# A change to a kernel

A Trainium2 kernel in raw Bass. Each change is traced through the code before it is run; then its result is given, and at the end why.

## The inputs

From the reference program:

~~~python
kernel_name = 'mk_gnn_preln_d4_gnn_r8_a6dd3f'
~~~

The reference program's inputs, by name, type and shape:

~~~text
x: float32 [6250, 64]
src: int32 [200000]
dst: int32 [200000]
edge_attr_16: float32 [200000, 16]
edge_attr_32: float32 [200000, 32]
L0_gnn_W_msg: float32 [2, 144, 128]
L0_gnn_b_msg: float32 [2, 128]
L0_gnn_W_ih: float32 [2, 192, 128]
L0_gnn_W_hh: float32 [2, 192, 64]
L0_gnn_b_ih: float32 [2, 192]
L0_gnn_b_hh: float32 [2, 192]
L1_gnn_W1: float32 [64, 128]
L1_gnn_b1: float32 [128]
L1_gnn_W2: float32 [128, 64]
L1_gnn_b2: float32 [64]
L2_gnn_W_l: float32 [64, 64]
L2_gnn_b_l: float32 [64]
L2_gnn_W_r: float32 [64, 64]
L2_gnn_W_e: float32 [16, 64]
L2_gnn_b_e: float32 [64]
L3_gnn_W1: float32 [64, 160]
L3_gnn_b1: float32 [64]
L3_gnn_W2: float32 [64, 64]
L3_gnn_b2: float32 [64]
L3_gnn_w_ih: float32 [192, 64]
L3_gnn_w_hh: float32 [192, 64]
L3_gnn_b_ih: float32 [192]
L3_gnn_b_hh: float32 [192]
~~~

## The kernel

This version passes the check below. Parts that the changes do not touch are left out, as marked.

~~~python
import concourse.bass as bass
from concourse import mybir
from contextlib import ExitStack
P = 128
N = 6250
E = 200000
H = 64
F16, F32 = 16, 32
NT = -(-N // P)
TB = 4
NB = -(-NT // TB)
NTP = NB * TB
CH = -(-E // P)
CHE = CH + 12
CHP = 13 * P
PAD_DST = 8191
GC = 6
TH = 3
GMAX = (CH + GC) * 171 >> 10
NG = -(-CH // GC)
RING = 8
AHEAD = 4
DEEP = 4
PAD_C = NG * GC
NV = NG - 1 + NT
VW = 316
VB = VW // 4 - 1
GL = NG + 3
FAR = 4096.0
SC = 6
SMAX = -(-(CH + 1) // (2 * SC))
RAW = 2 * 2 * SC
RBG = 4
RBLK = RBG * RAW
RBMAX = -(-SMAX // RBG)
EPS = 1e-5
DW = 8
WT = P // DW
NW = NT * WT
WL = 16
WK = 7
WP = NW // WK
WC = NT * DW
GW = 3
GF = 4
GS = GF + 2
WARM = 16
NTQ = (NT + 3) // 4
CHB = CH + 5
DENSE = 4
ONES_F = 0x42600000
SHIFTED_F = 0x42000000
GWMAX = -(-(CH + GW) // GW)
TC = NT * P
E16W = F16 + 1
HX = H + 2 + E16W
SCALE = 8.0
BIG_BITS = 0x40404040
# ... lines 59 to 65 left out
ALU = mybir.AluOpType
ACT = mybir.ActivationFunctionType
AX = mybir.AxisListType.X
ds = bass.ds
def gnn(nc, D, out):
    with ExitStack() as ctx:
        def sb(name, shape, dt=f32):
            return ctx.enter_context(nc.sbuf_tensor(name, shape, dt))
        def ps(name, shape):
            return ctx.enter_context(nc.psum_tensor(name, shape, f32))
        def sem(name):
            return ctx.enter_context(nc.semaphore(name))
# ... lines 78 to 80 left out
        def part(width):
            used[0] += width
            assert used[0] <= CHE * E16W
            return arena[:, used[0] - width:used[0]]
        def part3(n, f):
            return part(n * f).rearrange("p (n f) -> p n f", f=f)
# ... lines 87 to 107 left out
        rcnt = sb("rcnt", [P, NTP])
        has = sb("has", [P, NTP])
        src_i = sb("src_i", [P, CHP], i32)
        dst_s = sb("dst_s", [P, CHP], i16)
# ... lines 112 to 120 left out
        pcol_i = sb("pcol_i", [P, 1], i32)
        pcol = sb("pcol", [P, 1])
        tbase = sb("tbase", [P, NTP])
        ident = sb("ident", [P, P])
        ident_h = sb("ident_h", [P, P], bf16)
        ones_c = sb("ones_c", [P, 1])
        zrow_h = sb("zrow_h", [1, WC], bf16)
        W = {k: sb("sb_" + k, list(a.shape)) for k, a in D.items() if k[0] == "w"}
# ... lines 129 to 137 left out
        VR = 4
# ... lines 139 to 167 left out
        def build_part(width):
            bp[0] += width
            assert bp[0] <= CHE * E16W
            return arena[:, bp[0] - width:bp[0]]
# ... lines 172 to 178 left out
        HI = GW * WC // 4
# ... lines 180 to 205 left out
        def late_part(width):
            lp[0] += width
            assert lp[0] <= 2 * CHP
            return late[:, lp[0] - width:lp[0]]
        def late_part3(n, f):
            return late_part(n * f).rearrange("p (n f) -> p n f", f=f)
        def parts3(a):
            return a.bitcast(bf16).rearrange("p (n f) -> p n f", f=3 * H)
# ... lines 214 to 217 left out
        def edge_part(width):
            edge_used[0] += width
            assert edge_used[0] <= 3 * CHP
            return scr[:, edge_used[0] - width:edge_used[0]]
        grow = edge_part(RING * GC * H).rearrange("p (r n f) -> p r n f", r=RING, f=H)
        msg_w = auxT_w[:, 0:DEEP * GC * 3 * H]
        msg = msg_w.rearrange("p (q n k f) -> p q n k f", q=DEEP, k=3, f=H)
        msg_h = msg_w.bitcast(bf16).rearrange("p (q n k f w) -> p q n k f w", q=DEEP, k=3, f=H, w=2)[:, :, :, :, :, 1]
        net_used = [0]
        def net_part():
            net_used[0] += DEEP * GC * P // 2
            assert net_used[0] <= TC
            return arena[:, net_used[0] - DEEP * GC * P // 2:net_used[0]]
        masks = net_part().bitcast(bf16).rearrange("p (q d j) -> p q d j", q=DEEP, j=GC)
        onehotT = net_part().bitcast(bf16).rearrange("p (q e) -> p q e", q=DEEP)
        dst_rows = net_part().bitcast(bf16).rearrange("p (q e) -> p q e", q=DEEP)
        e32t = net_part()[0:2 * F32, :].rearrange("p (q e) -> p q e", q=DEEP)
        drel = sb("drel", [P, 4, GC], i16)
        gath_w = late_part(GC * 3 * H // 2)
        gath = parts3(gath_w)
        qblk = gath_w[:, 0:TB * H].rearrange("p (n f) -> p n f", f=H)
        qsp = hsp[1]
        hstage = late_part3(TB, HX)
        hT = late_part(TB * P)[0:HX, :]
        uT_odd = aT
        hT_odd = late[0:HX, 0:TB * P]
        rz = late_part3(TB, 2 * H)
        rest0 = late_part3(TB, H)
        rest1 = late_part3(TB, H)
        ps_front = ps("ps_front", [P, 3, 512])
        ps_back = ps("ps_back", [P, 3, 512])
        ps_zz = ps_front[:, 0:2, :]
        ps_t = ps_front[:, 2, :]
        ps_a = ps_back[:, 0, :]
        ps_m = ps_back[:, 1, :]
        ps_acc = ps_back[:, 2, :]
        ps_z = [ps_zz[:, 0, :], ps_zz[:, 1, :]]
        ps_g_odd = ps_zz[:, :, :].rearrange("p b (c f) -> p (b c) f", f=256)
        ps_g = ps("ps_g", [P, TB, 256])
        ps_d = ps_g[:, :, :].rearrange("p (b c) f -> p b (c f)", b=2)
        ps_pq = ps_acc[:, :].rearrange("p (n f) -> p n f", f=2 * H)
        edge_z = [z[:, :, 0:2 * 3 * H].rearrange("p b (c k f) -> p b c k f", c=2, k=3) for z in (ps_front, ps_back)]
        bank_w = [ps_z[0], ps_z[1], ps_t, ps_a]
        bank_c = [ps_t, ps_a, ps_m]
        table = nc.dram_tensor("table", (NT * P, 3 * H), bf16).ap()
        ptable = nc.dram_tensor("ptable", (NT * P, H), f32).ap()
        a_dram = nc.dram_tensor("a_dram", (NT, P, TC // 4), f32).ap()
        low_dram = nc.dram_tensor("low_dram", (CHP * P,), bf16).ap()
        s_x = sem("s_x")
        s_load = sem("s_load")
        s_cst = sem("s_cst")
        s_cum = sem("s_cum")
        s_rel = sem("s_rel")
        s_relf = sem("s_relf")
        s_ones = sem("s_ones")
        s_cumd = sem("s_cumd")
        s_mm = sem("s_mm")
        s_dst = sem("s_dst")
        s_edge = sem("s_edge")
        s_zero = sem("s_zero")
        s_bnd = sem("s_bnd")
        s_bndf = sem("s_bndf")
        s_tab = sem("s_tab")
        s_wsem = sem("s_wsem")
        s_keys = sem("s_keys")
        s_woh = [sem(f"s_woh{i}") for i in range(GS)]
        s_win = sem("s_win")
        s_winf = [sem(f"s_winf{i}") for i in range(GF)]
        s_at = [sem("s_at0"), sem("s_at1")]
        s_ast = [sem("s_ast0"), sem("s_ast1")]
        s_atf = [sem("s_atf0"), sem("s_atf1")]
        s_build = sem("s_build")
        s_al = [sem(f"s_al{j}") for j in range(4)]
        s_alf = [sem(f"s_alf{j}") for j in range(4)]
        s_or = sem("s_or")
        s_d = sem("s_d")
        s_df = sem("s_df")
        s_sp1 = sem("s_sp1")
        s_sp2 = sem("s_sp2")
        s_hsp = sem("s_hsp")
        s_flag1 = sem("s_flag1")
        s_flag = sem("s_flag")
        s_v = sem("s_v")
        s_pool = sem("s_pool")
        s_sq = sem("s_sq")
        s_sqd = sem("s_sqd")
        s_oh = sem("s_oh")
        s_ohT = sem("s_ohT")
        s_seg = [sem(f"s_seg{b}") for b in range(TH)]
        s_e16 = sem("s_e16")
# ... lines 308 to 322 left out
        s_accf = sem("s_accf")
        s_et = [sem(f"s_et{q}") for q in range(DEEP)]
        s_db = [sem(f"s_db{q}") for q in range(DEEP)]
        s_sg = sem("s_sg")
        s_done = sem("s_done")
# ... lines 328 to 363 left out
        def upper(a):
            return a.bitcast(bf16).rearrange("p n (f w) -> p n f w", w=2)[:, :, :, 1]
        def bc(ap2, n):
            return ap2.unsqueeze(2).broadcast_to([ap2.shape[0], ap2.shape[1], n])
        def first_chunk(eng, lo, g, size=GC, last=CH + GC - 1):
            return nc.s_assert_within(eng.snap(lo + g * size), 0, last, skip_runtime_bounds_check_because=
                                      "the last group starts at or below this chunk")
        def visits(eng, block, first, last):
            lim = [(0, PAD_C), (0, PAD_C), (0, NT - 1), (0, NT - 1), (1, NG), (0, PAD_C)]
            _, vals = nc.values_load_multi_w_load_instructions(
                visit_tab[0:1, ds(block, 1), first:last, :].rearrange("o b a w -> o (b a w)"), engines=[eng.engine],
                min_val=0, max_val=PAD_C, skip_runtime_bounds_check_because="groups, chunks and tiles of the visits")
            vals = [nc.s_assert_within(r, *lim[first + k // 4], skip_runtime_bounds_check_because="the counts bound it")
                    for k, r in enumerate(vals)]
            return [vals[m::4] for m in range(4)]
        def all_visits(eng, first, last, visit):
            for n, regs in enumerate(visits(eng, 0, first, last)):
                visit(n, n, *regs)
            with eng.Fori(1, NV // 4 - 1) as i:
                for m, regs in enumerate(visits(eng, i, first, last)):
                    visit(None, m, *regs)
            for n0 in (NV // 4 * 4 - 4, NV // 4 * 4):
                for m, regs in enumerate(visits(eng, n0 // 4, first, last)):
                    if n0 + m < NV:
                        visit(n0 + m, m, *regs)
        def load_runs(eng, words, lims):
            _, vals = nc.values_load_multi_w_load_instructions(
                words, engines=[eng.engine], min_val=0, max_val=CH,
                skip_runtime_bounds_check_because="chunk numbers and counts")
            return [nc.s_assert_within(r, 0, lims[k // (len(vals) // len(lims))],
                                       skip_runtime_bounds_check_because="the search bounds it")
                    for k, r in enumerate(vals)]
        def load_range(eng, t, which=(0, 1)):
            lim = [(0, CH - 1), (1, GMAX), (0, NT * GMAX), (1, SMAX), (1, RBMAX), (1, RBG), (0, CH - 1), (1, RBMAX)]
            k0, k1 = which[0], which[-1] + 1
            _, vals = nc.values_load_multi_w_load_instructions(
                tile_tab[0:1, ds(t, 1), k0:k1].rearrange("o w a -> o (w a)"), engines=[eng.engine],
                min_val=0, max_val=NT * GMAX, skip_runtime_bounds_check_because="chunk numbers and counts")
            return [nc.s_assert_within(vals[k - k0], *lim[k], skip_runtime_bounds_check_because="the search bounds it")
                    for k in which]
# ... lines 404 to 408 left out
        SPLIT = [(0, 13), (13, 26), (26, 39), (39, NT)]
        PT_B = 8
        PT_SPLIT = [(0, PT_B * TB), (PT_B * TB, NT)]
        block = ctx.enter_context(nc.Block())
        @block.sync
        def _(sp):
# ... lines 415 to 422 left out
            def store(t, b):
                sp.wait_ge(s_at[b], 1)
                sp.sem_inc(s_at[b], -1)
                sp.dma_start(a_dram[ds(t, 1), :, :].rearrange("o p c -> p (o c)"), amat_w[b]).then_inc(s_ast[b], 16)
            def stored(b):
                sp.wait_ge(s_ast[b], 16)
                sp.sem_inc(s_ast[b], -16)
                sp.sem_inc(s_atf[b], 1)
# ... lines 431 to 439 left out
            def load_tile(t, b):
                sp.wait_ge(s_alf[b], 1)
                sp.sem_inc(s_alf[b], -1)
                sp.dma_start(amat_w[b], a_dram[ds(t, 1), :, :].rearrange("o p c -> p (o c)")).then_inc(s_al[b], 16)
            def dense():
                with sp.Fori(0, NT // 4) as i:
                    for b in range(4):
                        load_tile(i * 4 + b, b)
                load_tile(NT - 1, 0)
            def write_table(k):
                sp.dma_start(table.rearrange("(t p) f -> p t f", p=P), hsp[k % 2][:, :, :]).then_inc(s_tw, 16)
                sp.wait_ge(s_tw, 16)
                sp.sem_inc(s_tw, -16)
                sp.sem_inc(s_twd, 1)
# ... lines 454 to 478 left out
            def group(g, r, landed):
                if isinstance(g, int) and not AHEAD <= g < NG - RING + AHEAD:
                    pass
                else:
                    done = sp.value_load(group_tab[0:1, ds(g - AHEAD, 1)], min_val=1, max_val=NV)
                    sp.wait_ge(s_done, done)
                    sp.sem_inc(s_free, 1)
                sp.wait_ge(s_row[r], landed)
                sp.sem_inc(s_land, 1)
# ... lines 488 to 500 left out
        def _(pool):
# ... lines 502 to 524 left out
            pool.memset(zrow_h[:, :], 0.0)
            pool.memset(ones_c[:, :], 1.0).then_inc(s_ones, 1)
            pool.memset(flag[:, :], 0)
            pool.memset(aux[:, :, :], 0.0)
# ... lines 529 to 532 left out
            def residues(pair):
                for b, c in pair:
                    features = e16a[:, ds(c, SC), :]
                    pool.wait_ge(s_e3f, 1)
                    pool.sem_inc(s_e3f, -1)
                    pool.tensor_tensor(eparts[:, b, 1, :, :], features, upper(features), ALU.subtract).then_inc(s_pool, 1)
                for b, c in pair:
                    pool.wait_ge(s_pool, 1)
                    pool.sem_inc(s_pool, -1)
                    pool.tensor_tensor(eparts[:, b, 2, :, :], eparts[:, b, 1, :, :], eparts_h[:, b, 1, :, :],
                                       ALU.subtract).then_inc(s_e3, 1)
            with pool.Fori(0, NV // 4) as i:
                four = [(m, c) for m, (c,) in enumerate(visits(pool, i, 0, 1))]
                residues(four[0:2])
                residues(four[2:4])
            residues([(m, c) for m, (c,) in enumerate(visits(pool, NV // 4, 0, 1))][0:NV % 4])
            pool.wait_ge(s_last, 1)
            pool.sem_inc(s_last, -1)
# ... lines 551 to 575 left out
            def after(ins):
                ins.then_inc(s_pool, 1)
                pool.wait_ge(s_pool, 1)
                pool.sem_inc(s_pool, -1)
            def split_block(parts, n):
                pool.wait_ge(s_hb, 1)
                pool.sem_inc(s_hb, -1)
                r0, r1 = rest0[:, 0:n, :], rest1[:, 0:n, :]
                after(pool.tensor_copy(r0, qblk[:, 0:n, :]))
                pool.sem_inc(s_qf, 1)
                after(pool.tensor_copy(parts[:, :, 0:H], r0))
                after(pool.tensor_tensor(r1, r0, parts[:, :, 0:H], ALU.subtract))
                after(pool.tensor_copy(parts[:, :, H:2 * H], r1))
                after(pool.tensor_tensor(r0, r1, parts[:, :, H:2 * H], ALU.subtract))
                after(pool.tensor_copy(parts[:, :, 2 * H:3 * H], r0))
            def split_blocks(k):
                to = hsp[(k + 1) % 2]
                with pool.Fori(0, NB - 1) as b:
                    split_block(to[:, ds(b * TB, TB), :], TB)
                t = (NB - 1) * TB
                split_block(to[:, t:NT, :], NT - t)
                pool.sem_inc(s_hsp, 1)
                if k < 4:
                    pool.sem_inc(s_hrdy, 1)
# ... lines 600 to 614 left out
        def _(act):
            def norm():
                act.wait_ge(s_sq, 1)
                act.sem_inc(s_sq, -1)
                act.activation(pair[:, :, 0:H], pair[:, :, H:], ACT.Square).then_inc(s_sqd, 1)
                act.wait_ge(s_sq, 1)
                act.sem_inc(s_sq, -1)
                act.activation(rstd[:, :], rstd[:, :], ACT.Sqrt).then_inc(s_sqd, 1)
            def copy_uT(to=uT):
                act.wait_ge(s_tp, 1)
                act.sem_inc(s_tp, -1)
                act.sem_inc(s_stgf, 1)
                act.copy(to[:, :], ps_t[:, :]).then_inc(s_uT, 1)
            def copy_hT(to=hT):
                act.copy(to[:, :], ps_m[0:HX, :]).then_inc(s_hT, 1)
            def gates(g):
                act.wait_ge(s_gt, 1)
                act.sem_inc(s_gt, -1)
                act.wait_ge(s_rzf, 1)
                act.sem_inc(s_rzf, -1)
                act.activation(rz[:, :, :], g[:, :, H:3 * H], ACT.Sigmoid).then_inc(s_rz, 1)
                act.wait_ge(s_cd, 1)
                act.sem_inc(s_cd, -1)
                act.activation(cand[:, :, :], cand[:, :, :], ACT.Tanh).then_inc(s_th, 1)
            def gru():
                act.preload_act_table(ACT.Sigmoid)
                def turned(odd):
                    copy_uT(uT_odd if odd else uT)
                    copy_hT(hT_odd if odd else hT)
                def block(odd, more=True):
                    gates(ps_g_odd if odd else ps_g)
                    if more:
                        turned(odd)
                turned(False)
                turned(True)
                with act.Fori(0, NB // 2 - 1):
                    block(False)
                    block(True)
                block(False)
                block(True, False)
                block(False, False)
            def split(parts, rows, rest, scale=1.0):
                for i in range(len(SPLIT)):
                    t0, t1 = SPLIT[i]
                    if i == 0:
                        act.wait_ge(s_sp1, 1)
                        act.sem_inc(s_sp1, -1)
                    act.activation(parts[:, t0:t1, 0:H], rows[:, t0:t1, :], ACT.Copy, scale=scale).then_inc(s_sp2, 1)
                for p in (1, 2):
                    for t0, t1 in SPLIT:
# ... lines 665 to 672 left out
            def relative(c, t, m):
                act.wait_ge(s_relf, 1)
                act.sem_inc(s_relf, -1)
                act.activation(drel[:, m, :], dst_s[:, ds(c, GC)], ACT.Identity, bias=tbase[:, ds(t, 1)]).then_inc(s_rel, 1)
            def features(n, m, c, c2, t2):
                act.wait_ge(s_e1f, 1)
                act.sem_inc(s_e1f, -1)
                act.copy(eparts[:, m, 0, :, :], e16a[:, ds(c, SC), :]).then_inc(s_e1, 1)
                if n is None or n + 2 < NV:
                    relative(c2, t2, (m + 2) % 4)
            t1 = act.value_load(visit_tab[0:1, 0:1, 3, 3:4].rearrange("o b w -> o (b w)"), min_val=0, max_val=NT - 1)
# ... lines 684 to 696 left out
            def all_keys(t, b):
                return act.activation(keys[:, b * CHP:(b + 1) * CHP, :], bc(lokey, 2), ACT.Identity,
                                      bias=neg_base[:, t:t + 1])
            def tile_keys(before, b):
                lo, n = load_range(act, before, (6, 7))
                with act.Fori(0, n) as g:
                    c = first_chunk(act, lo, g, RBG * 2 * SC, CH - 1)
                    act.activation(keys[:, ds(c + b * CHP, RBG * 2 * SC), :], bc(lokey[:, ds(c, RBG * 2 * SC)], 2),
                                   ACT.Identity, bias=neg_base[:, ds(before + 1, 1)])
                act.drain().then_inc(s_keys, 1)
            def build_tile(b):
                act.wait_ge(s_atf[b], 1)
                act.sem_inc(s_atf[b], -1)
                for w in range(WT):
                    act.wait_ge(s_win, 1)
                    act.sem_inc(s_win, -1)
                    act.sem_inc(s_woh[w % GF], 1)
                    act.activation(amat[b][:, :, w * DW:(w + 1) * DW],
                                   bank_w[w % GF][:, 0:WC].rearrange("p (s d) -> p s d", d=DW), ACT.Copy,
                                   scale=1.0 / SCALE, saturate=False).then_inc(s_winf[w % GF], 1)
                act.drain().then_inc(s_at[b], 1)
            act.wait_ge(s_build, 1)
# ... lines 719 to 739 left out
            def product(op):
                act.wait_ge(s_a, 1)
                act.sem_inc(s_a, -1)
                op().then_inc(s_aT, 1)
            def root():
                act.preload_act_table(ACT.Sqrt)
                act.wait_ge(s_sq, 1)
                act.sem_inc(s_sq, -1)
                act.activation(rstd4[:, :], rstd4[:, :], ACT.Sqrt).then_inc(s_sqd, 1)
# ... lines 749 to 751 left out
            gates(ps_g)
            act.sem_inc(s_gtf, 1)
            with act.Fori(1, NB):
                copy_uT()
                copy_hT()
                root()
                act.preload_act_table(ACT.Sigmoid)
                gates(ps_g)
                act.sem_inc(s_gtf, 1)
            root()
            with act.Fori(0, NB):
                copy_uT()
                product(lambda: act.activation(aT[:, :], ps_a[:, :], ACT.Relu, bias=W["w_b1c"][:, 0:1]))
            act.preload_act_table(ACT.Sqrt)
            with act.Fori(0, NB):
                root()
            def late_hT():
                act.wait_ge(s_tp, 1)
                act.sem_inc(s_tp, -1)
                copy_hT()
            def mean_block(after):
                copy_uT()
                product(lambda: act.copy(aT[0:H, :], ps_a[0:H, :]))
                after()
                root()
            mean_block(lambda: None)
            with act.Fori(1, NB):
                mean_block(late_hT)
            late_hT()
            def edge_rows(c, m):
                act.dma_start(dst_rows[:, m, :], low_dram[ds(c * P, GC * P)].partition_broadcast(P)).then_inc(s_db[m], 16)
                act.dma_start(e32t[:, m, :], D["e32g"][ds(c * (P * F32), GC * P * F32)].rearrange(
                    "(k e) -> k e", k=2 * F32)).then_inc(s_et[m], 16)
            def visit(n, m, c):
                act.wait_ge(s_y, 1)
                act.sem_inc(s_y, -1)
                act.activation(msg[:, m, :, 0, :], msg[:, m, :, 2, :], ACT.Relu).then_inc(s_r1, 1)
                if n is None or n + DEEP < NV:
                    edge_rows(c, m)
            for m, (c,) in enumerate(visits(act, 0, 0, 1)):
                edge_rows(c, m)
            all_visits(act, 5, 6, visit)
            gru()
        @block.tensor
        def _(pe):
            def zero_acc(stop):
                return pe.matmul(ps_acc[:, 0:3 * H], zrow_h[0:1, 0:P], zrow_h[0:1, 0:3 * H], start=not stop, stop=stop)
            def spread(k):
                total = pe.value_load(tile_tab[0:1, NT:NT + 1, 2], min_val=0, max_val=NT * GMAX)
                first = pe.snap(total * k * big)
                with pe.Fori(0, NT) as t:
                    (ng,) = load_range(pe, t, (1,))
                    before = pe.value_load(tile_tab[0:1, ds(t, 1), 2:3].rearrange("o w a -> o (w a)"), min_val=0, max_val=NT * GMAX)
                    pe.wait_ge(s_accf, 1)
                    pe.sem_inc(s_accf, -1)
                    zero_acc(False)
                    def add(g):
                        landed = pe.snap((first + before + g + 1) * 16)
                        for b in range(TH):
                            pe.wait_ge(s_oh, 1)
                            pe.sem_inc(s_oh, -1)
                            for j in (2 * b, 2 * b + 1):
                                pe.wait_ge(s_g[j], landed)
                                m = pe.matmul(ps_acc[:, 0:3 * H], onehot[:, j, :], gath[:, j, :], start=False, stop=False)
                            m.then_inc(s_seg[b], 1)
                            pe.drain().then_inc(s_gf[b], 1)
                    with pe.Fori(0, ng) as g:
                        add(g)
                    zero_acc(True).then_inc(s_acc, 1)
            def edge_net():
                def new(t, m):
                    z = (ps_front, ps_back)[m % 2]
                    pe.wait_ge(s_ohT, 1)
                    pe.sem_inc(s_ohT, -1)
                    for j in range(GC):
                        pe.matmul(z[:, j // 2, j % 2 * 3 * H:(j % 2 + 1) * 3 * H], onehotT[:, m, j * P:(j + 1) * P],
                                  qsp[:, ds(t, 1), :], start=j % 2 == 0, stop=False)
                    for b in range(TH):
                        last = pe.matmul(edge_z[m % 2][:, b, :, 0, :], e32t[:, m, b * P:(b + 1) * P],
                                         W["w_e3"][:, :].rearrange("p (c f) -> p c f", f=H), start=False, stop=True)
                    last.then_inc(s_z, 1)
                def seg(m):
                    pe.wait_ge(s_rl, 1)
                    pe.sem_inc(s_rl, -1)
                    for j in range(GC):
                        last = pe.matmul(ps_d[:, m % 2, 0:3 * H], masks[:, m, :, j], msg_h[:, m, j, :, :],
                                         start=j == 0, stop=j == GC - 1)
                    last.then_inc(s_sg, 1)
                def visit(n, m, t):
                    if n is None or n + 2 < NV:
                        new(t, (m + 2) % DEEP)
                    seg(m)
                new(0, 0)
# ... lines 845 to 847 left out
            def front(u, hh):
                pe.wait_ge(s_stg, 1)
                pe.sem_inc(s_stg, -1)
                if u:
                    for j in range(TB):
                        last = pe.transpose(ps_t[:, j * P:(j + 1) * P], stage[:, j, :], ident[:, :])
                if hh:
                    for j in range(TB):
                        last = pe.transpose(ps_m[0:HX, j * P:(j + 1) * P], hstage[:, j, :], ident[:, :])
                last.then_inc(s_tp, 1)
            def turned():
                pe.wait_ge(s_uT, 1)
                pe.sem_inc(s_uT, -1)
                pe.wait_ge(s_hT, 1)
                pe.sem_inc(s_hT, -1)
            def gate_products(k, odd=False):
                g, u, hh = (ps_g_odd, uT_odd, hT_odd) if odd else (ps_g, uT, hT)
                for j in range(TB):
                    col = slice(j * P, (j + 1) * P)
                    pe.matmul(g[:, j, :], hh[:, col], W[f"w_h{k}"][:, :], start=True, stop=False)
                    last = pe.matmul(g[:, j, 0:3 * H], u[:, col], W[f"w_i{k}"][:, :], start=False, stop=True)
                last.then_inc(s_gt, 1)
            def gru(k):
                def block(odd, more=True):
                    gate_products(k, odd)
                    for i in range(WARM):
                        pe.matmul(ps_a[:, 0:P], ident_h[:, :], ident_h[:, :], start=True, stop=True)
                    turned()
                    if more:
                        front(True, True)
                front(True, True)
                turned()
                front(True, True)
                with pe.Fori(0, NB // 2 - 1):
                    block(False)
                    block(True)
                block(False)
                block(True, False)
                gate_products(k)
            def tile(k, b):
                pe.wait_ge(s_al[b], 16)
                pe.sem_inc(s_al[b], -16)
                pe.wait_ge(s_df, 1)
                pe.sem_inc(s_df, -1)
                for i in range(NT):
                    last = pe.matmul(ps_z[b % 2][:, 0:3 * H], amat[b][:, i, :], hsp[k % 2][:, i, :],
                                     start=(i == 0), stop=(i == NT - 1))
                last.then_inc(s_d, 1)
            def dense(k):
                with pe.Fori(0, NT // 4):
                    for b in range(4):
                        tile(k, b)
                tile(k, 0)
            def late_rows():
                pe.wait_ge(s_hst, 1)
                pe.sem_inc(s_hst, -1)
                for j in range(TB):
                    last = pe.transpose(ps_m[0:HX, j * P:(j + 1) * P], hstage[:, j, :], ident[:, :])
                last.then_inc(s_tp, 1)
            def late_products():
                pe.wait_ge(s_hT, 1)
                pe.sem_inc(s_hT, -1)
                pe.wait_ge(s_accf, 1)
                pe.sem_inc(s_accf, -1)
                for j in range(TB):
                    last = pe.matmul(ps_pq[:, j, :], hT[0:H + 2, j * P:(j + 1) * P], W["w_pq"][:, :], start=True, stop=True)
                last.then_inc(s_pq, 1)
            def layer(k, first=None, second=None, hh=None, pq=False):
                def turn():
                    front(True, hh is not None)
                def product(b):
                    pe.wait_ge(s_uT, 1)
                    pe.sem_inc(s_uT, -1)
                    first(b).then_inc(s_a, 1)
                def gates():
                    if hh is None:
                        pe.wait_ge(s_aT, 1)
                        pe.sem_inc(s_aT, -1)
                    else:
                        turned()
                    pe.wait_ge(s_gtf, 1)
                    pe.sem_inc(s_gtf, -1)
                    if hh is None:
                        for j in range(TB):
                            last = second(j, slice(j * P, (j + 1) * P))
# ... lines 933 to 935 left out
                def block(b, late, tiles=(None, None, None)):
                    if tiles[0] is not None:
                        tile(k, tiles[0])
                    turn()
                    if tiles[1] is not None:
                        tile(k, tiles[1])
                    if hh is not None:
                        gates()
                    else:
                        product(b)
                    if late:
                        late_rows()
                    if tiles[2] is not None:
                        tile(k, tiles[2])
                    if late:
                        late_products()
                    if hh is None:
                        gates()
                pe.wait_ge(s_hsp, 1)
# ... lines 955 to 984 left out
                        def product(u, j, **flags):
                            return pe.matmul(bank_w[i][:, 0:WC], oh_lo[u][:, j, :], oh_hi[u][:, j, :],
                                             **{"start": False, "stop": False, **flags})
# ... lines 988 to 1014 left out
            for k in range(3):
                m = pe.matmul(ps_acc[:, k:k + 1], rowg[:, k, 0:P].rearrange("o p -> o p"), ones_c[0:1, 0:1], start=True, stop=True)
            m.then_inc(s_cols, 1)
            pe.wait_ge(s_ge, 1)
# ... lines 1019 to 1025 left out
            def feature_sums(m):
                pe.wait_ge(s_e1, 1)
                pe.sem_inc(s_e1, -1)
                pe.wait_ge(s_e3, 1)
                pe.sem_inc(s_e3, -1)
                pe.wait_ge(s_oh, 1)
                pe.sem_inc(s_oh, -1)
                for j in range(SC):
                    last = pe.matmul(bank_w[m][:, 0:3 * E16W], otile[:, m, :, j], eparts_h[:, m, :, j, :],
                                     start=j == 0, stop=j == SC - 1)
                last.then_inc(s_st, 1)
            with pe.Fori(0, NV // 4):
                for m in range(4):
                    feature_sums(m)
            for m in range(NV % 4):
                feature_sums(m)
            pe.wait_ge(s_cum, 1)
# ... lines 1043 to 1075 left out
            pe.sem_inc(s_or, -1)
            pe.matmul(ps_m[0:1, 0:1], ones_c[:, :], lohi[:, 7:8], start=True, stop=True).then_inc(s_flag1, 1)
            pe.wait_ge(s_flag, 1)
            pe.sem_inc(s_flag, -1)
# ... lines 1080 to 1092 left out
            def mean(b):
                pe.matmul(ps_a[:, :], W["w_l"][:, :], uT[:, :], start=True, stop=False)
                return pe.matmul(ps_a[:, :], W["w_le"][:, :], auxT[:, ds(b * (TB * P), TB * P)], start=False, stop=True)
# ... lines 1096 to 1101 left out
        def _(v):
            def link(ins):
                ins.then_inc(s_v, 1)
                v.wait_ge(s_v, 1)
                v.sem_inc(s_v, -1)
            def block_of(buf, b):
                return buf[:, ds(b * TB, TB), :]
# ... lines 1109 to 1132 left out
                link(v.tensor_scalar(rstd4[:, :], rstd4[:, :], 1.0 / H, EPS, ALU.mult, ALU.add))
                v.reciprocal(rstd4[:, :], rstd4[:, :]).then_inc(s_sq, 1)
                v.wait_ge(s_sqd, 1)
                v.sem_inc(s_sqd, -1)
                link(v.scalar_tensor_tensor(out=block_of(h, b), in0=cand[:, :, :], scalar=0.0,
                                            in1=bc(rstd4[:, :], H), op0=ALU.max, op1=ALU.mult))
            def make_onehots(c, b):
                v.wait_ge(s_seg[b], 1)
                v.sem_inc(s_seg[b], -1)
                v.tensor_tensor(onehot[:, 2 * b:2 * b + 2, :], bc(dst_s[:, ds(c + 2 * b, 2)], P),
                                itile[:, :].unsqueeze(1).broadcast_to([P, 2, P]), ALU.is_equal).then_inc(s_oh, 1)
            def tile_sum(t):
                v.wait_ge(s_acc, 1)
                v.sem_inc(s_acc, -1)
                link(v.tensor_reduce(pair[:, ds(t, 1), 0:H],
                                     ps_acc[:, 0:3 * H].rearrange("p (k f) -> p f k", k=3), AX, ALU.add))
                v.sem_inc(s_accf, 1)
            def spread():
                with v.Fori(0, NT) as t:
                    lo, ng = load_range(v, t)
                    link(v.tensor_scalar(itile[:, :], iota_h[:, 0:P], tbase[:, ds(t, 1)], None, ALU.subtract))
                    with v.Fori(0, ng) as g:
                        c = first_chunk(v, lo, g)
                        for b in range(TH):
                            make_onehots(c, b)
                    tile_sum(t)
                link(v.tensor_scalar(pair[:, 0:NT, 0:H], pair[:, 0:NT, 0:H], 1.0 / SCALE, None, ALU.mult))
            def edge_net():
                def mask(m, n2):
                    return v.tensor_tensor(masks[:, m, :, :], drel[:, n2, :].unsqueeze(1).broadcast_to([P, P, GC]),
                                           itiles[:, :, :], ALU.is_equal)
                def relative(c, t, n2):
                    return v.tensor_scalar(drel[:, n2, :], dst_s[:, ds(c, GC)], tbase[:, ds(t, 1)], None, ALU.add)
                def turned(m):
                    v.wait_ge(s_db[m], 16)
                    v.sem_inc(s_db[m], -16)
                    v.wait_ge(s_et[m], 16)
                    v.sem_inc(s_et[m], -16)
                    v.tensor_scalar(onehotT[:, m, :], dst_rows[:, m, :], pcol[:, 0:1], None, ALU.is_equal).then_inc(s_ohT, 1)
                def summed(m):
                    v.wait_ge(s_sg, 1)
                    v.sem_inc(s_sg, -1)
                    return v.tensor_reduce(red[:, m % 2, :], ps_d[:, m % 2, 0:3 * H].rearrange("p (k f) -> p f k", k=3),
                                           AX, ALU.add)
                def total(t, m):
                    sums = pair[:, ds(t, 1), 0:H].rearrange("p t f -> p (t f)")
                    return v.tensor_tensor(sums, sums, red[:, m % 2, :], ALU.add)
                def visit(n, m, c2, t2, before, g1):
                    def has(k):
                        return n is None or 0 <= n + k < NV
                    q = nc.s_assert_within(v.snap((g1 + (RING - 1)) % RING), 0, RING - 1,
                                           skip_runtime_bounds_check_because="the remainder of a group's number")
                    v.wait_ge(s_z, 1)
                    v.sem_inc(s_z, -1)
                    v.wait_ge(s_land, v.snap(g1 & 511))
                    z = edge_z[m % 2]
                    sums = msg[:, m, :, 2, :].rearrange("p (b c) f -> p b c f", c=2)
                    def add(k, other):
                        return v.tensor_tensor(sums, z[:, :, :, k, :], other, ALU.add)
                    def linked(links):
                        v.wait_ge(s_v, links)
                        v.sem_inc(s_v, -links)
                    links = 1 if has(-3) else 0
                    add(0, grow[:, ds(q, 1), :, :].rearrange("p r (b c) f -> p (r b) c f", c=2)).then_inc(s_v, 1)
                    if has(1):
                        mask((m + 1) % DEEP, (m + 1) % 2)
                    linked(1 + links)
                    add(1, sums).then_inc(s_v, 1)
                    links = 0
                    if has(2):
                        relative(c2, t2, m % 2).then_inc(s_v, 1)
                        links += 1
                    linked(1 + links)
                    add(2, sums).then_inc(s_y, 1)
                    if has(2):
                        turned((m + 2) % DEEP)
                    v.wait_ge(s_r1, 1)
                    v.sem_inc(s_r1, -1)
                    v.sem_inc(s_done, 1)
                    v.tensor_tensor(msg[:, m, :, 1, :], msg[:, m, :, 0, :], msg_h[:, m, :, 0, :], ALU.subtract).then_inc(s_v, 1)
                    links = 1
                    if has(-2):
                        summed(m).then_inc(s_v, 1)
                        links += 1
                    linked(links)
                    v.tensor_tensor(msg[:, m, :, 2, :], msg[:, m, :, 1, :], msg_h[:, m, :, 1, :], ALU.subtract).then_inc(s_rl, 1)
                    if has(-2):
                        total(before, m).then_inc(s_v, 1)
                v.memset(pair[:, :, 0:H], 0.0)
                t1 = v.value_load(visit_tab[0:1, 0:1, 3, 3:4].rearrange("o b w -> o (b w)"), min_val=0, max_val=NT - 1)
                c1 = v.value_load(visit_tab[0:1, 0:1, 3, 0:1].rearrange("o b w -> o (b w)"), min_val=0, max_val=PAD_C)
                link(v.tensor_copy(drel[:, 0, :], dst_s[:, 0:GC]))
                mask(0, 0)
                link(relative(c1, t1, 1))
                for m in range(2):
                    turned(m)
                all_visits(v, 1, 5, visit)
                v.wait_ge(s_v, 1)
                v.sem_inc(s_v, -1)
                for k in (NV - 2, NV - 1):
                    before = visits(v, (k + 2) // 4, 1, 5)[(k + 2) % 4][2]
                    link(summed(k))
                    link(total(before, k))
            def put_rows(b):
                link(v.tensor_copy(hstage[:, :, 0:H], block_of(h, b)))
                v.tensor_copy(hstage[:, :, H + 2:HX], block_of(aux_s, b)).then_inc(s_stg, 1)
            def to_split(b):
                v.wait_ge(s_qf, 1)
                v.sem_inc(s_qf, -1)
                v.tensor_scalar(qblk, block_of(h, b), SCALE, None, ALU.mult).then_inc(s_hb, 1)
            def candidates(g=ps_g):
                v.wait_ge(s_rz, 1)
                v.sem_inc(s_rz, -1)
                link(v.tensor_tensor(cand[:, :, :], rz[:, :, 0:H], g[:, :, 3 * H:], ALU.mult))
                v.tensor_tensor(cand[:, :, :], cand[:, :, :], g[:, :, 0:H], ALU.add).then_inc(s_cd, 1)
            def mixed(b):
                v.wait_ge(s_th, 1)
                v.sem_inc(s_th, -1)
                link(v.tensor_tensor(dif[:, :, :], block_of(h, b), cand[:, :, :], ALU.subtract))
                link(v.tensor_tensor(dif[:, :, :], dif[:, :, :], rz[:, :, H:], ALU.mult))
                v.sem_inc(s_rzf, 1)
            def add_to_x(b):
                link(v.tensor_tensor(dif[:, :, :], dif[:, :, :], cand[:, :, :], ALU.add))
                link(v.tensor_tensor(block_of(x, b), block_of(x, b), dif[:, :, :], ALU.add))
            def gru(k):
                def put(b):
                    link(v.tensor_copy(stage[:, :, :], block_of(pair, b)))
                    put_rows(b)
                def stage_free():
                    v.wait_ge(s_stgf, 1)
                    v.sem_inc(s_stgf, -1)
                def block(b, odd, more=True):
                    if more:
                        stage_free()
                        put(b + 2)
                    candidates(ps_g_odd if odd else ps_g)
                    mixed(b)
                    if k == 0:
                        link(v.tensor_tensor(block_of(h, b), dif[:, :, :], cand[:, :, :], ALU.add))
                        to_split(b)
                    else:
                        add_to_x(b)
                put(0)
                stage_free()
                put(1)
                with v.Fori(0, NB // 2 - 1) as i:
                    block(i * 2, False)
                    block(i * 2 + 1, True)
                block(NB - 3, False)
                block(NB - 2, True, False)
                block(NB - 1, False, False)
                stage_free()
            def layer(staged, update, early=None, phases=True, pq=None):
                def stage_free():
                    if phases:
                        v.wait_ge(s_stgf, 1)
                        v.sem_inc(s_stgf, -1)
                def red(j):
                    v.wait_ge(s_d, 1)
                    v.sem_inc(s_d, -1)
                    v.sem_inc(s_alf[j], 1)
                    link(v.tensor_reduce(stage[:, j, 0:H], ps_z[j % 2][:, 0:3 * H].rearrange("p (k f) -> p f k", k=3),
                                         AX, ALU.add))
                    v.sem_inc(s_df, 1)
                def from_pair(b):
                    link(v.tensor_copy(stage[:, :, 0:H], pair[:, ds(b * TB, TB), 0:H]))
                def step(b, late):
                    stage_free()
                    for j in range(TB - 1):
                        red(j)
                    if late:
                        pq(b - 2)
                    if early:
                        early()
                    red(TB - 1)
                    staged(b)
                    update(b - 1)
# ... lines 1310 to 1356 left out
                if pq:
                    pq(NB - 1)
                    v.sem_inc(s_pt, 1)
            def split(parts, rows, rest, scale=1.0):
                v.sem_inc(s_sp1, 1)
                for t0, t1 in SPLIT:
                    v.wait_ge(s_sp2, 1)
                    v.sem_inc(s_sp2, -1)
                    v.scalar_tensor_tensor(out=rest[:, t0:t1, :], in0=rows[:, t0:t1, :], scalar=scale,
                                           in1=parts[:, t0:t1, 0:H], op0=ALU.mult, op1=ALU.subtract).then_inc(s_sp1, 1)
                for t0, t1 in SPLIT:
# ... lines 1368 to 1378 left out
                def field(k, b0=0, b1=VB):
                    return visit_tab[:, b0:b1, k, :]
                def at(row, first, b0=0, b1=VB):
                    return row[:, first + 4 * b0:first + 4 * b1].rearrange("o (b w) -> o b w", w=4)
# ... lines 1383 to 1393 left out
            def low_rows():
                v.wait_ge(s_dl, 16)
                link(v.tensor_scalar(low_i, low_i, P - 1, None, ALU.bitwise_and))
                link(v.tensor_copy(low_b, low_i))
                v.sem_inc(s_low, 1)
                link(v.memset(hstage[:, :, H:H + 2], 1.0))
# ... lines 1400 to 1402 left out
                def tile(t, b):
                    v.wait_ge(s_d, 1)
                    v.sem_inc(s_d, -1)
                    link(v.tensor_tensor(ored, ored, amat[b].rearrange("p s d -> p (s d)").bitcast(i32),
                                         ALU.bitwise_or))
                    v.sem_inc(s_alf[b], 1)
                    link(v.tensor_reduce(pair[:, ds(t, 1), 0:H],
                                         ps_z[b % 2][:, 0:3 * H].rearrange("p (k f) -> p f k", k=3), AX, ALU.add))
                    v.sem_inc(s_df, 1)
# ... lines 1412 to 1415 left out
            def build_tile(t, dense=False):
# ... lines 1417 to 1419 left out
                for k in range(WT):
# ... lines 1421 to 1424 left out
                    def group(c, u):
                        v.wait_ge(s_woh[u], 1)
                        v.sem_inc(s_woh[u], -1)
                        v.tensor_tensor(oh_lo[u].rearrange("p j (s a) -> p j s a", a=2),
                                        iota_w[:, k, :, :].unsqueeze(1).broadcast_to([P, GW, P // 2, 2]),
                                        keys[:, ds(c + at, GW), :].unsqueeze(2).broadcast_to([P, GW, P // 2, 2]),
                                        ALU.is_equal)
                        v.tensor_tensor(oh_hi_i[u],
                                        src_hot[:, ds(c, GW), :].unsqueeze(3).broadcast_to([P, GW, NT, 2]),
                                        dst_word[:, ds(c, GW), :].unsqueeze(2).broadcast_to([P, GW, NT, 2]),
                                        ALU.mult).then_inc(s_wsem, 1)
# ... lines 1436 to 1458 left out
            v.tensor_scalar(neg_base[:, :], cidx[:, 0:NTP], float(-WT * P), float(WT * P), ALU.mult, ALU.add)
            v.tensor_copy(pcol[:, :], pcol_i[:, :])
            link(v.tensor_copy(itiles[:, :, :], bc(cidx[:, 0:P], SC)))
            v.tensor_scalar(itiles[:, :, :], itiles[:, :, :], -1.0, None, ALU.add)
# ... lines 1463 to 1499 left out
            def sixths(to, of):
                link(v.tensor_scalar(rowf[:, 2, :], of, float(-(-(1 << 14) // GC)), None, ALU.mult))
                link(v.tensor_copy(rowi[:, 2, :], rowf[:, 2, :]))
                link(v.tensor_scalar(rowi[:, 3, :], rowi[:, 2, :], 14, None, ALU.arith_shift_right))
                link(v.tensor_copy(to, rowi[:, 3, :]))
# ... lines 1505 to 1534 left out
            def feature_sums():
                def summed(t, m):
                    sums = sums3[:, ds(t, 1), :].rearrange("p t f -> p (t f)")
                    return v.tensor_tensor(sums, sums, bank_w[m][:, 0:3 * E16W], ALU.add)
                def multiplied():
                    v.wait_ge(s_st, 1)
                    v.sem_inc(s_st, -1)
                    v.sem_inc(s_e3f, 1)
                    v.sem_inc(s_e1f, 1)
                def linked(links):
                    v.wait_ge(s_v, links)
                    v.sem_inc(s_v, -links)
                def visit(n, m, before):
                    if n is None or n >= 3:
                        linked(1)
                        if n is None or n + 3 < NV:
                            v.sem_inc(s_relf, 3 if n == 3 else 1)
                    v.wait_ge(s_rel, 1)
                    v.sem_inc(s_rel, -1)
                    v.tensor_tensor(otile[:, m, :, :], drel[:, m, :].unsqueeze(1).broadcast_to([P, P, GC]),
                                    itiles[:, :, :], ALU.is_equal).then_inc(s_oh, 1)
                    if n is None or n >= 2:
                        multiplied()
                        summed(before, (m + 2) % 4).then_inc(s_v, 1)
# ... lines 1559 to 1638 left out
            def gru_staged(b):
                link(v.tensor_tensor(stage[:, :, H:], block_of(h, b), bc(deg[:, ds(b * TB, TB)], H), ALU.mult))
                put_rows(b)
            def gru_update(b):
                mixed(b)
                add_to_x(b)
                norm_block(b)
                link(v.tensor_tensor(block_of(h, b), block_of(h, b), bc(dinv[:, ds(b * TB, TB)], H), ALU.mult))
                to_split(b)
            layer(gru_staged, gru_update, early=candidates)
            def conv_sum(b):
                link(v.tensor_tensor(stage[:, :, 0:H], stage[:, :, 0:H], block_of(h, b), ALU.add))
                return v.tensor_tensor(stage[:, :, 0:H], stage[:, :, 0:H], bc(dinv[:, ds(b * TB, TB)], H), ALU.mult)
            def conv_staged(b):
                conv_sum(b).then_inc(s_stg, 1)
            def scaled(b):
                v.wait_ge(s_gt, 1)
                v.sem_inc(s_gt, -1)
                link(v.tensor_tensor(block_of(h, b), ps_g[:, :, 0:H], bc(dinv[:, ds(b * TB, TB)], H), ALU.mult))
                v.sem_inc(s_gtf, 1)
                to_split(b)
            layer(conv_staged, scaled)
            def conv_out(b):
                link(conv_sum(b))
                link(v.tensor_tensor(block_of(x, b), block_of(x, b), stage[:, :, 0:H], ALU.add))
                link(v.tensor_tensor(block_of(x, b), block_of(x, b),
                                     W["w_b2r"][:, :].unsqueeze(1).broadcast_to([P, TB, H]), ALU.add))
                norm_block(b)
                to_split(b)
            layer(conv_out, lambda b: None, phases=False)
            def mean_staged(b):
                link(v.tensor_copy(stage[:, :, H:], block_of(h, b)))
                v.tensor_tensor(stage[:, :, 0:H], stage[:, :, 0:H], bc(rcnt[:, ds(b * TB, TB)], H),
                                ALU.mult).then_inc(s_stg, 1)
            def added(b):
                v.wait_ge(s_gt, 1)
                v.sem_inc(s_gt, -1)
                link(v.tensor_tensor(block_of(x, b), block_of(x, b), ps_g[:, :, 0:H], ALU.add))
                v.sem_inc(s_gtf, 1)
                norm_block(b)
                v.tensor_copy(hstage[:, :, 0:H], block_of(h, b)).then_inc(s_hst, 1)
            def tables(b):
                v.wait_ge(s_pq, 1)
                v.sem_inc(s_pq, -1)
                v.wait_ge(s_qf, 1)
                v.sem_inc(s_qf, -1)
                link(v.tensor_copy(qblk, ps_pq[:, :, H:2 * H]))
                v.sem_inc(s_hb, 1)
                link(v.tensor_copy(pair[:, ds(b * TB, TB), H:], ps_pq[:, :, 0:H]))
                v.sem_inc(s_accf, 1)
# ... lines 1689 to 1692 left out
def kernel(**inputs):
# ... lines 1694 to 1696 left out
    I = {k: np.asarray(a) for k, a in inputs.items()}
    def edges(a, pad):
        full = np.full((CHP * P,) + a.shape[1:], pad, a.dtype)
        full[:E] = a
        return full
    def put(shape, *parts):
        full = np.zeros(shape, np.float32)
        for r, c, a in parts:
            full[r:r + a.shape[0], c:c + a.shape[1]] = a
        return full
# ... lines 1707 to 1711 left out
    A = {
# ... lines 1713 to 1719 left out
    def gates(k, w_ih, w_hh, b_ih, b_hh):
        wi, wh = w_ih.T, w_hh.T
        A[f"w_i{k}"] = put((P, 3 * H), (0, 0, wi[:, 2 * H:]), (0, H, wi[:, :2 * H]))
        A[f"w_h{k}"] = put((HX, 4 * H), (0, H, wh), (H, 0, b_ih[None, 2 * H:]), (H, H, b_ih[None, :2 * H]),
                           (H + 1, H, b_hh[None]))
# ... lines 1725 to 1741 left out
    A = {k: np.ascontiguousarray(a) for k, a in A.items()}
    nc = bacc.Bacc("TRN2", target_bir_lowering=False, num_devices=1)
    D = {k: nc.dram_tensor("in_" + k, a.shape, mybir.dt.from_np(a.dtype), kind="ExternalInput").ap()
         for k, a in A.items()}
    out = nc.dram_tensor("out_nm", (P, NTP * H), f32, kind="ExternalOutput").ap()
# ... lines 1747 to 1751 left out
~~~

## The check

Each version is built for the chip and then run in the instruction-level simulator with its race detector on. The run must end, and the outputs must be finite and agree with the reference within bounds. A version can fail by a data race, a semaphore race, a deadlock, NaN or inf, wrong values, a read of memory that it has not written, or a refusal by the build. The simulator fills memory that was never written with NaN and refuses most reads of bytes that still belong to an earlier tile.

## Change 1, to the kernel above

~~~diff
--- before.py
+++ after.py
@@ -267,6 +267,8 @@
         s_load = sem("s_load")
         s_cst = sem("s_cst")
         s_cum = sem("s_cum")
+        s_far = sem("s_far")
+        s_near = sem("s_near")
         s_rel = sem("s_rel")
         s_relf = sem("s_relf")
         s_ones = sem("s_ones")
@@ -782,14 +784,36 @@
                 act.dma_start(dst_rows[:, m, :], low_dram[ds(c * P, GC * P)].partition_broadcast(P)).then_inc(s_db[m], 16)
                 act.dma_start(e32t[:, m, :], D["e32g"][ds(c * (P * F32), GC * P * F32)].rearrange(
                     "(k e) -> k e", k=2 * F32)).then_inc(s_et[m], 16)
+            def turned(m):
+                act.wait_ge(s_db[m], 16)
+                act.sem_inc(s_db[m], -16)
+                act.wait_ge(s_et[m], 16)
+                act.sem_inc(s_et[m], -16)
+                act.activation(dst_rows[:, m, :], dst_rows[:, m, :], ACT.Abs, scale=-1.0, bias=pcol[:, 0:1]).then_inc(s_far, 1)
+                act.wait_ge(s_far, 1)
+                act.sem_inc(s_far, -1)
+                act.activation(onehotT[:, m, :], dst_rows[:, m, :], ACT.Relu, scale=-1.0, bias=ones_c[:, 0:1]).then_inc(s_far, 1)
+            def handed():
+                act.wait_ge(s_far, 1)
+                act.sem_inc(s_far, -1)
+                act.sem_inc(s_ohT, 1)
             def visit(n, m, c):
+                if n is None or n + 2 < NV:
+                    turned((m + 2) % DEEP)
                 act.wait_ge(s_y, 1)
                 act.sem_inc(s_y, -1)
+                if n is None or n + 2 < NV:
+                    handed()
                 act.activation(msg[:, m, :, 0, :], msg[:, m, :, 2, :], ACT.Relu).then_inc(s_r1, 1)
                 if n is None or n + DEEP < NV:
                     edge_rows(c, m)
             for m, (c,) in enumerate(visits(act, 0, 0, 1)):
                 edge_rows(c, m)
+            act.wait_ge(s_near, 1)
+            act.sem_inc(s_near, -1)
+            for m in range(2):
+                turned(m)
+                handed()
             all_visits(act, 5, 6, visit)
             gru()
         @block.tensor
@@ -1163,12 +1187,6 @@
                                            itiles[:, :, :], ALU.is_equal)
                 def relative(c, t, n2):
                     return v.tensor_scalar(drel[:, n2, :], dst_s[:, ds(c, GC)], tbase[:, ds(t, 1)], None, ALU.add)
-                def turned(m):
-                    v.wait_ge(s_db[m], 16)
-                    v.sem_inc(s_db[m], -16)
-                    v.wait_ge(s_et[m], 16)
-                    v.sem_inc(s_et[m], -16)
-                    v.tensor_scalar(onehotT[:, m, :], dst_rows[:, m, :], pcol[:, 0:1], None, ALU.is_equal).then_inc(s_ohT, 1)
                 def summed(m):
                     v.wait_ge(s_sg, 1)
                     v.sem_inc(s_sg, -1)
@@ -1204,8 +1222,6 @@
                         links += 1
                     linked(1 + links)
                     add(2, sums).then_inc(s_y, 1)
-                    if has(2):
-                        turned((m + 2) % DEEP)
                     v.wait_ge(s_r1, 1)
                     v.sem_inc(s_r1, -1)
                     v.sem_inc(s_done, 1)
@@ -1224,8 +1240,7 @@
                 link(v.tensor_copy(drel[:, 0, :], dst_s[:, 0:GC]))
                 mask(0, 0)
                 link(relative(c1, t1, 1))
-                for m in range(2):
-                    turned(m)
+                v.sem_inc(s_near, 1)
                 all_visits(v, 1, 5, visit)
                 v.wait_ge(s_v, 1)
                 v.sem_inc(s_v, -1)
~~~

### Trace

1. The diff, hunk by hunk.
 - Semaphores `s_far` and `s_near` are added.
 - ACT gains `turned(m)`: it waits on `s_db[m]` and `s_et[m]`, rewrites `dst_rows[:, m]` in place, then writes `onehotT[:, m]`. It also gains `handed()`, which raises `s_ohT`.
 - ACT `visit` calls `turned((m + 2) % DEEP)` before its `s_y` wait and `handed()` after it. ACT's prologue waits on `s_near` and turns slots 0 and 1.
 - Vector loses `turned` in three places: the definition, the call in `visit`, and the prologue loop. The prologue loop becomes `v.sem_inc(s_near, 1)`.

2. Values. `dst_rows` is bf16 and loaded from `low_dram`, which holds destinations masked with `P - 1`, so 0..127 (the pad 8191 gives 127). The first activation gives |p - low|, an integer at most 127, exact in bf16. The second gives Relu(1 - d): 1 for d = 0, 0 for d = 1, and 0 for d = 127. That equals the removed `is_equal`. Input and output of the first activation are the same elements at the same width, so no shifted overlap arises.

3. Operands. `pcol` and `ones_c` are [P, 1] fp32 in SBUF, legal as ACT bias. "ScalarE: Activation LUTs" in the Trainium skill says relu and abs sit in every table set and that a pass places the loads, so neither function depends on which set is active. `pcol` is written by `v.tensor_copy(pcol[:, :], pcol_i[:, :])`, ahead of a `link` on the same engine and long before `s_near`. Is `ones_c` written before ACT reads it? Pool does `memset(ones_c[:, :], 1.0).then_inc(s_ones, 1)` early. The wait on `s_ones` is in unprinted lines. PE reads `ones_c` in the `ps_acc` column products and in the flag product, phases before the layers whose PE results ACT consumes. That chain puts the memset before ACT's read.

4. `s_far` by hand. Prologue, m = 0: the first activation raises it to 1, the wait and decrement bring it to 0, the second raises it to 1, and `handed` brings it to 0. m = 1 repeats this. In `visit`, the second activation's 1 remains over the `s_y` wait. Nothing else raises `s_far` in that span, and `handed` clears it under the same condition that guarded `turned`. The same-engine write then read of `dst_rows` is covered by the first wait.

5. Counts. NG = 261, NT = 49, NV = 309. `turned` runs for n with n + 2 < 309, so n = 0..306, which is 307 times, plus 2 in the prologue: 309. `edge_rows` runs 4 times plus n = 0..304, also 309. In `Fori(1, 76)` the None visits are n = 4..303, all inside both bounds. PE's `new` consumes 2 + 307 if the partly unprinted prologue issues the second `new`, as it had to against Vector's two increments. `s_ohT` balances.

6. DMA into slots. At visit n, `edge_rows(c, m)` rewrites `dst_rows[:, m]`. ACT turned that slot in visit n - 2 (in the prologue for n = 0, 1) and waited for the second activation in `handed`. For n = 4, slot 0 was turned in visit 2 and is refilled in visit 4. `s_db[0]` was taken down by 16 in visit 2 before its next increment, so one DMA at a time uses it. `e32t[:, m]` is read by PE's `new` for visit n, whose last matmul raises `s_z`. Vector then raises `s_y`, and ACT waits for that before issuing the DMA. Both slots are free by then.

7. Can ACT overwrite `onehotT` while PE reads it? `turned` in visit n precedes that visit's `s_y` wait. It writes slot (n + 2) % 4, last read by `new` for visit n - 2. ACT has already passed `s_y` of visit n - 1, whose `add` follows `s_z` of n - 1, and PE completes matmuls in order. For n = 2, slot 0: `new(0)` is finished because `s_y` of visit 1 was met. Closed with a visit to spare.

8. The removed block carried another order. PE's `new` for n + 2 writes `edge_z[n % 2]`, which Vector reads in `add(0)`, `add(1)`, `add(2)` of visit n. Formerly the `s_ohT` increment came from a Vector instruction behind `add(2)`. Does the new increment lose this? `add(2, sums).then_inc(s_y, 1)` fires at completion, ACT waits on it, and only then does `handed()` raise `s_ohT`. The bank reads are over before PE overwrites. The placement after `s_y` is what keeps it. PE's need for landed `e32t` travels the same way, since ACT waited on `s_et[m]`.

9. Prologue order. PE's first `new` writes `ps_front` and the next `ps_back`, banks Vector read in earlier phases, and `onehotT` lies in the arena used earlier. ACT's `s_near` wait follows `link(relative(c1, t1, 1))`, so all earlier Vector work has completed. The waits Vector took before its former `turned` calls are inherited too. The initial `edge_rows` calls keep their place.

10. Deadlock question. ACT visit n waits for the DMA issued in visit n - 2 (in the prologue for n = 0, 1), then `s_y` of n. Vector reaches `s_y` of n with `s_z` of n, from PE's visit n - 2 (or prologue), which needs `s_ohT` from ACT visit n - 2. Vector's `summed` in visit n needs `seg` of n - 2, which PE runs after `new` of n, already fed. PE visit n then needs `handed` of ACT visit n, which waits for `s_y` of n and, through `s_far`, for ACT's own activation. At n = 307 and 308 neither `new` nor `handed` runs. No cycle. At the start ACT waits on `s_near`, and Vector raises it without needing the new ACT work.

11. Vector's own links. `turned` raised no `s_v`, so `linked(1 + links)` and the later totals are unchanged. The first `tensor_tensor` after `s_r1` reads `msg[.., 0, ..]`, ordered by that wait. The mask written in visit n overwrites the one used by `seg` of n - 3, whose sum Vector awaited in visit n - 1.

12. Semaphore race on `s_ohT`. All its increments now come from ACT's sequencer in one order, and PE alone waits and decrements. With both prologue increments in, the value is 2, then PE takes one each. `s_near` has one increment and one wait.

13. Weighing. The riskiest new access is PE's overwrite of `edge_z` after ACT's hand-over, closed by `act.wait_ge(s_y, 1)` ahead of `handed()`. The remaining doubt is the unprinted wait on `s_ones`. The forecast is a pass.

Verdict before the run: it passes the check (chance of passing: 88 in 100).

### Result

The version passed the check.

## Why change 1 passed

A near version failed with a data race:

~~~text
PsumBankConflict: PSUM bank conflict (core 0): PE WRITE(ps_back) and the earlier DVE READ(ps_back) both use PSUM bank 5, partitions 0-31, and nothing orders them: the earlier instruction is DVE instruction #3928 and engine PE is only synchronized with DVE instructions through #3927.
Prior Instruction I-19186 : DVE TensorCopy out=[dt.float32@arena_set+12480:[[26775, 128], [128, 4], [1, 64]]] in=[dt.float32@ps_back_set+1024:[[1536, 128], [128, 4], [1, 64]]]  update:S[s_v]++1
[cut]
~~~

From that version to this one:

~~~diff
--- before.py
+++ after.py
@@ -269,4 +269,5 @@
         s_cum = sem("s_cum")
         s_far = sem("s_far")
+        s_near = sem("s_near")
         s_rel = sem("s_rel")
         s_relf = sem("s_relf")
@@ -792,5 +793,9 @@
                 act.wait_ge(s_far, 1)
                 act.sem_inc(s_far, -1)
-                act.activation(onehotT[:, m, :], dst_rows[:, m, :], ACT.Relu, scale=-1.0, bias=ones_c[:, 0:1]).then_inc(s_ohT, 1)
+                act.activation(onehotT[:, m, :], dst_rows[:, m, :], ACT.Relu, scale=-1.0, bias=ones_c[:, 0:1]).then_inc(s_far, 1)
+            def handed():
+                act.wait_ge(s_far, 1)
+                act.sem_inc(s_far, -1)
+                act.sem_inc(s_ohT, 1)
             def visit(n, m, c):
                 if n is None or n + 2 < NV:
@@ -798,4 +803,6 @@
                 act.wait_ge(s_y, 1)
                 act.sem_inc(s_y, -1)
+                if n is None or n + 2 < NV:
+                    handed()
                 act.activation(msg[:, m, :, 0, :], msg[:, m, :, 2, :], ACT.Relu).then_inc(s_r1, 1)
                 if n is None or n + DEEP < NV:
@@ -803,6 +810,9 @@
             for m, (c,) in enumerate(visits(act, 0, 0, 1)):
                 edge_rows(c, m)
+            act.wait_ge(s_near, 1)
+            act.sem_inc(s_near, -1)
             for m in range(2):
                 turned(m)
+                handed()
             all_visits(act, 5, 6, visit)
             gru()
@@ -1231,4 +1241,5 @@
                 mask(0, 0)
                 link(relative(c1, t1, 1))
+                v.sem_inc(s_near, 1)
                 all_visits(v, 1, 5, visit)
                 v.wait_ge(s_v, 1)
~~~

The weakest place is the start of the edge phase. PE's `new` for slot 1 writes `ps_back`, including the bank where `ps_pq` lies, while Vector's last `tables` copy, `link(v.tensor_copy(pair[:, ds(b * TB, TB), H:], ps_pq[:, :, 0:H]))`, may still be reading it. The only wait inside `new` is on `s_ohT`.

Before the change Vector raised `s_ohT` itself, after that link. In the near version ACT raised it from the landed DMAs alone. The message shows the lost edge: DVE #3928, a TensorCopy reading `ps_back_set+1024` with steps 1536, 128, 1 and updating `s_v`, matches this copy. PE was synchronized only through #3927.

This version puts `v.sem_inc(s_near, 1)` after `link(relative(c1, t1, 1))`, and ACT waits on `s_near` before turning anything. The `link` waits mean the copy has completed by then.

The same order is needed per visit: `handed()` after `act.wait_ge(s_y, 1)` keeps PE off `edge_z[m % 2]` until `add(2, sums)` is done. That visit race in the near version was not run to a message.

The deciding rule, from the message, is that a PE write and a DVE read of one bank need an order. The PSUM page of the Trainium skill agrees: the chip raises `PSUM_COLLISION` instead of stalling.

The trace in hindsight. The forecast was right. Steps 8 and 9 decided it: they asked what order the removed Vector increment carried, and found it again in `s_y` before `handed()` and in `s_near`. The near run confirms the risk of step 9, though the trace named only "banks Vector read in earlier phases", not the `ps_pq` copy.

The recount gives NG = 261, NV = 309, 307 + 2 turns and 305 + 4 row loads. Step 3 rested partly on the left-out wait on `s_ones`, and step 5 on PE's left-out prologue. The pass settles for the simulator that `ones_c` is ordered before ACT reads it and that PE's waits on `s_ohT` are met.

To carry over. When the producer of a semaphore moves to another engine, list every earlier access that its increment ordered, PSUM bank reads included, at the phase start as well as in the loop, and find what orders each now, an existing wait or a new one.
